# A change to a kernel

A Trainium2 kernel in raw Bass. Each change is traced through the code before it is run; then its result is given, and at the end why.

## The inputs

The reference program's inputs, by name, type and shape:

~~~text
L0_attn_x: float32 [4, 512, 256]
L0_attn_Wx: float32 [512, 256]
L0_attn_Wz: float32 [512, 256]
L0_attn_WB: float32 [8192, 256]
L0_attn_WC: float32 [8192, 256]
L0_attn_Wdt: float32 [64, 256]
L0_attn_Wlam: float32 [64, 256]
L0_attn_Wth: float32 [4096, 256]
L0_attn_A_log: float32 [64]
L0_attn_Bn_w: float32 [128]
L0_attn_Cn_w: float32 [128]
L0_attn_B_bias: float32 [64, 128]
L0_attn_C_bias: float32 [64, 128]
L0_attn_Wout: float32 [256, 512]
L0_ffn_Wr: float32 [64, 256]
L0_ffn_Wg: float32 [64, 256, 96]
L0_ffn_Wu: float32 [64, 256, 96]
L0_ffn_Wd: float32 [64, 96, 256]
~~~

## The kernel

This version passes the check below. Parts that the changes do not touch are left out, as marked.

~~~python
from contextlib import ExitStack, nullcontext
import numpy as np
import concourse.bass as bass
from concourse import mybir
F32 = mybir.dt.float32
F32R = mybir.dt.float32r
I32, U32 = mybir.dt.int32, mybir.dt.uint32
ALU = mybir.AluOpType
ACT = mybir.ActivationFunctionType
AX_X = mybir.AxisListType.X
P = 128
BATCH, SEQ, D = 4, 512, 256
SG = 2
KD = D // P
NE, NI, TOPK = 64, 96, 8
TT = SEQ // P
RT = SG * TT
NH2 = BATCH // SG
NRB = 2 * NE
LB = NRB + NE
HEAD = NE // 2
# ... lines 22 to 24 left out
SLOTS = LB * P
NH, HP, NS = 64, 8, 128
NP = NH // 2
CL = 64
NC = SEQ // CL
# ... lines 30 to 40 left out
class Signal:
    def __init__(self, every, ctx, nc, name, ahead=0, unit=1):
        self.sem, self.first, self.unit = ctx.enter_context(nc.semaphore(name)), 1 + ahead, unit
        every.append(self)
    def at(self, n):
        return n * self.unit + self.first
# ... lines 47 to 54 left out
def build(nc, x_in, w_gu, w_down, w_router, w_att, w_x, w_z, w_dtl, w_dth, a_log, w_out, bias_in, norm_w_in,
          rank_in, ident_in, cst_in, out):
    with ExitStack() as ctx:
# ... lines 58 to 60 left out
        def arr(name):
            return Signal(signals, ctx, nc, name, unit=16)
        def soft(name):
            return Signal(signals, ctx, nc, name, ahead=-1, unit=16)
# ... lines 65 to 89 left out
        before, every = sb("before", [P, P], F32R), sb("every", [P, P], F32R)
        col = sb("col", [P, 2])
        idx = sb("idx", [P, NH2 * RT * TOPK], U32)
        w8 = sb("w8", [P, NH2 * RT, TOPK])
        owner = sb("owner", [1, NRB], I32)
        need = sb("need", [1, NE // 4 + NH2], I32)
        rest0 = sb("rest0", [P, NE])
        full0, own0 = sb("full0", [P, 1]), sb("own0", [P, 1])
        keep = sb("keep", [P, RT, D])
        ic = [sb(f"ic{i}", [P, 1], U32) for i in range(2)]
        with ExitStack() as ffn_ctx:
# ... lines 101 to 104 left out
            top, slot8 = sb("top", [P, RT, TOPK]), sb("slot8", [P, RT, TOPK])
# ... lines 106 to 110 left out
            xt = [keep, sb("xt1", [P, RT, D])]
            rank_raw = xt[1][:, :, :].rearrange("p t d -> p (t d)")[:, 0:2 * P + 2]
            xg = [xh[:, :, :].bitcast(F32).rearrange("p k (b d) -> p (k b) d", d=D), xl[:, :, :].bitcast(F32).rearrange("p k (b d) -> p (k b) d", d=D),
                  sb("xg2", [P, 4, D])]
            slot, nth, fourth = (sb(n, [P, RT * TOPK]) for n in ("slot", "nth", "fourth"))
            wd = [sb(f"wd{i}", [NI, D]) for i in range(NWD)]
# ... lines 117 to 119 left out
            ys = [sb(f"ys{i}", [P, 4, D]) for i in range(NYS)]
            acc = [sb(f"acc{i}", [P, D]) for i in range(2)]
# ... lines 122 to 127 left out
            rows_of = lambda a: [a[:, i, j * D:(j + 1) * D] for i in range(KD) for j in range(SEQ // D)]
            flat = lambda a: a[:, :, :].rearrange("p t n -> p (t n)")
            yk = [[a[:, k, :] for k in range(TOPK)] for a in xt] + [
                rows_of(xc) + rows_of(sq), rows_of(xc1) + rows_of(sq1), rows_of(xn1) + [flat(a)[:, i * D:(i + 1) * D] for a in (lg, ex) for i in range(2)]]
        xd, yd = (nc.dram_tensor(n, [SLOTS, D], F32, kind="Internal").ap() for n in ("xd", "yd"))
# ... lines 133 to 153 left out
        wb_raw, th_raw = keep[:, 0:4, :].rearrange("p t d -> p (t d)"), sb("th_raw", [P, D])
        acc4, ykq = keep[:, 4:8, :], sb("ykq", [P, D])
# ... lines 156 to 161 left out
        neg_a = sb("neg_a", [NH, 1])
        bias = sb("bias", [P, NP, 4])
        norm_w = sb("norm_w", [P, 4])
        stdr = decay_t[0:36, :, :, :].rearrange("p k q a -> p (k q a)")
        NORM_ROWS = slice(28, 36)
        rc_in, rc = sb("rc_in", [P, 32]), sb("rc", [P, 32])
        dks = [xc[:, i, :] for i in range(2)]
        m1, own = sq[:, 0, :], sq[:, 1, :]
        cinv = sq[:, 0, 0:TT * NH].rearrange("p (t n) -> p t n", t=TT)
        one, cum = sb("one", [P, 1]), sb("cum", [P, SEQ])
        ones = one[:, :].to_broadcast([P, SEQ])
        ytmp = cum[0:CL, 0:SEQ // 2]
        afr = ths
        dth = rot[0][0:NH, 0, :]
        alpha = rot[0][0:NH, 1, :]
        alpha0 = rot[0][0:NH, 2, :]
        dect = rot[0][0:NH, 3, :]
        hrow = rot[1][0:NH, 0:3, :].rearrange("p a b -> p (a b)")[:, 0:ROWW]
        dtk = tmp[:, 0, :].rearrange("p (s t n) -> p s t n", s=2, t=TT)
        lamk = tmp[:, 1, :].rearrange("p (s t n) -> p s t n", s=2, t=TT)
        gam = tmp[:, 2, 0:TT * NH].rearrange("p (t n) -> p t n", t=TT)
        oml = tmp[:, 2, TT * NH:].rearrange("p (t n) -> p t n", t=TT)
        dlt = tmp[:, 3, 0:TT * NH].rearrange("p (t n) -> p t n", t=TT)
        coef = tmp[:, 3, TT * NH:].rearrange("p (t n) -> p t n", t=TT)
        silu_z = [sq4[:, f, :] for f in range(KI)]
        gated = rot[1]
        row_dram = nc.dram_tensor("row_dram", [NP, 2, ROWW], F32, kind="Internal").ap()
# ... lines 189 to 195 stand in the diff
        e_init, e_phase = ev("e_init"), ev("e_phase")
        e_mean, e_xc, e_sq, e_var, e_std, e_rstd, e_xn, e_xh, e_xl = (
            ev(n) for n in "e_mean e_xc e_sq e_var e_std e_rstd e_xn e_xh e_xl".split())
        e_lg, e_sub, e_ex, e_chain, e_mask, e_rank, e_tc, e_row = (
            ev(n) for n in "e_lg e_sub e_ex e_chain e_mask e_rank e_tc e_row".split())
        e_idx, e_owner, e_w8, e_xtT, e_xt = (ev(n) for n in "e_idx e_owner e_w8 e_xtT e_xt".split())
        e_xgT, e_xe, e_gu, e_sl, e_hh, e_hTm, e_hT, e_dn, e_ys = (
            ev(n) for n in "e_xgT e_xe e_gu e_sl e_hh e_hTm e_hT e_dn e_ys".split())
        e_cm, e_aT = ev("e_cm"), ev("e_aT")
        e_xo = ev("e_xo")
        def unread(e, dst, n):
            for _ in range(n):
                e.matmul(dst.rearrange("p (t n) -> p t n", n=P), before[:, :], every[:, :].unsqueeze(1).to_broadcast([P, TT, P]), start=True, stop=True)
        def end_phase(e, n, turning=0):
            e.drain().then_inc(e_phase.sem, 1)
            unread(e, bank[2][:, :], turning)
            e.wait_ge(e_phase.sem, e_phase.at(5 * (n + 1)))
            e.nop(nofuse=True)
        def stream(s):
            if isinstance(s, int):
                return lambda k: xs[:, s, k, :]
            return lambda k: xs[:, bass.ds(s, 1), k, :].rearrange("p a t -> p (a t)")
        e_rb = ev("e_rb")
        LN_TILES = [(xc, sq, xn, xh, xl, std, rstd, bank[2], bank[3]),
                    (xc1, sq1, xn1, None, None, std1, rstd1, bank[4], bank[5])]
        def layernorm_pe(e, r, streams, turning=False):
# ... lines 222 to 233 left out
            for r, x, xc, sq, xn, h, l, std, rstd, mb, vb in runs:
                unread(e, bank[6][:, :], 1 if turning else 0)
                e.wait_ge(e_rstd.sem, e_rstd.at(r + 1))
                for t in range(TT):
                    ins = e.matmul(mb[:, t * P:(t + 1) * P], rstd[:, t:t + 1].to_broadcast([P, P]), ident[:, :], start=True, stop=True)
# ... lines 239 to 276 left out
        def route_pe(e, g, h, r):
# ... lines 278 to 297 left out
            for t in range(RT - 1):
                n = RT - 1 - t
                e.matmul(rkb[:, (t + 1) * NE:].rearrange("p (t n) -> p t n", n=NE), every[:, :],
                         chosen[:, t, :].unsqueeze(1).to_broadcast([P, n, NE]), start=False, stop=t == RT - 2, skip_group_check=True)
# ... lines 302 to 313 left out
        e_mt, e_sct, e_land = ev("e_mt"), ev("e_sct"), ev("e_land")
# ... lines 315 to 317 left out
        def match_dve(e, g, h, i):
            k = i // 3
            if i % 3 == 0:
                slots = slot8[:, :, k:k + 1].to_broadcast([P, RT, NE])
# ... lines 322 to 327 left out
            e.wait_ge(e_mt.sem, e_mt.at(g * 3 * TOPK + i + 1))
        def route_dve(e, g, h, r):
# ... lines 330 to 338 left out
            wide = lambda a: a[:, :].unsqueeze(2).to_broadcast([P, RT, NE])
            per_expert = lambda a: a[:, :].unsqueeze(1).to_broadcast([P, RT, NE])
# ... lines 341 to 358 left out
            step(e.tensor_tensor_scan(part_of[:, :], col[:, 1:2].to_broadcast([P, NE]), col[:, 1:2].to_broadcast([P, NE]),
                                      float(NRB - 1), ALU.mult, ALU.add))
# ... lines 361 to 368 left out
            step(e.tensor_tensor_scan(cumb[:, :], col[:, 1:2].to_broadcast([P, NE]), nblk[:, :], 0.0, ALU.mult, ALU.add))
            if h == 0:
# ... lines 371 to 377 left out
                step(e.tensor_scalar(needf[:, :], part_of[0:1, 3:NE:4], full0[0:1, 0:1], float(NRB - 1), ALU.subtract, ALU.is_gt))
                e.tensor_scalar(need[:, 0:NE // 4], needf[:, :], 1.0, float(e_sct.at(2 * (g // NH2) + 1)), ALU.mult, ALU.add)
# ... lines 380 to 397 left out
            step(e.tensor_scalar(nth[:, :], slot[:, :], float(HEAD * P), float(NE * P), ALU.is_ge, ALU.mult))
            step(e.tensor_scalar(fourth[:, :], slot[:, :], float(NRB * P), -float((NRB + NE - HEAD) * P), ALU.is_ge, ALU.mult))
            step(e.tensor_tensor(slot[:, :], slot[:, :], nth[:, :], ALU.add))
            step(e.tensor_tensor(slot[:, :], slot[:, :], fourth[:, :], ALU.add))
            for part, rows in ((nth, P), (fourth, 4 * P)):
                step(e.tensor_scalar(part[:, :], slot[:, :], 1.0 / rows, -0.5 + 0.5 / rows, ALU.mult, ALU.add))
# ... lines 404 to 407 left out
            e.scalar_tensor_tensor(per_half(idx, h, RT * TOPK), slot[:, :], 4.0, fourth[:, :], ALU.mult, ALU.add).then_inc(e_idx.sem, 1)
            step(e.tensor_scalar(last_group[:, :], cumb[0:1, NE - 1:NE], -float(HEAD), 0.0, ALU.add, ALU.max))
            step(e.tensor_scalar(last_group[:, :], last_group[:, :], 0.25, 0.5 - 0.125, ALU.mult, ALU.add))
            step(e.tensor_scalar(last_group[:, :], last_group[:, :], MAGIC, None, ALU.add))
            e.tensor_scalar(need[:, NE // 4 + h:NE // 4 + h + 1], last_group[:, :], -MAGIC,
                            float(e_land.at(LB // 4 * (g // NH2) + (HEAD + NE) // 4)), ALU.add, ALU.add)
            step(e.tensor_scalar(past[:, :], cumb[:, :], col[:, 0:1], None, ALU.is_le))
            step(e.tensor_reduce(ecol[:, :], past[:, :], AX_X, ALU.add))
            if h == 0:
                e.scalar_tensor_tensor(own0[:, :], ecol[:, :], float(NE), ecol[:, :], ALU.is_lt, ALU.mult).then_inc(e_tc.sem, 1)
            else:
                e.tensor_tensor(ecol[:, :], ecol[:, :], own0[:, :], ALU.max).then_inc(e_tc.sem, 1)
            for i in range(3 * TOPK if h == 0 else 0):
                match_dve(e, g, h, i)
                if i == 2:
                    owner_dve(e, g, h)
            if h == 1:
                owner_dve(e, g, h)
            e.nop(nofuse=True).then_inc(e_w8.sem, 1)
            assert n[0] <= CHAIN
            for _ in range(CHAIN - n[0]):
                e.sem_inc(e_chain.sem, 1)
        GI = {0: 0, 2: 1, 3: 2}
        def scattered(e, h, c):
            if h == 1:
                e.wait_ge(a_sc.sem, a_sc.at(RT * TOPK * (c + 1)))
            for i in range(2 if h == 0 else 0):
                e.wait_ge(a_sp[i].sem, a_sp[i].at(RT * TOPK // 2 * (c + 1)))
        def scatter_pool(e, g, t):
            h = g % NH2
# ... lines 438 to 444 stand in the diff
        def gather_pool(e, g, t):
            h, v = g % NH2, GI[g]
            if t == 0:
                if g == 0:
                    e.wait_ge(e_land.sem, e_land.at(NRB // 4))
                else:
                    e.wait_ge(e_land.sem, e.value_load(need[0:1, NE // 4 + h:NE // 4 + h + 1], min_val=e_land.at((LB + HEAD + NE) // 4),
                                                       max_val=e_land.at(2 * LB // 4)))
                    e.nop(nofuse=True)
                scattered(e, 0, g // NH2)
                e.wait_ge(e_mt.sem, e_mt.at((g // NH2 + 1) * NH2 * 3 * TOPK))
            u = v * RT + t
            if u >= RING:
                e.wait_ge(e_cm.sem, e_cm.at((u - RING + 1) * TOPK))
            for k in range(TOPK):
                c = (h * RT + t) * TOPK + k
                e.indirect_dma_start(yk[u % RING][k], None, yd[0:NRB * P, :] if h == 0 else yd, bass.IndirectOffsetOnAxis(idx[:, c:c + 1], 0)).then_inc(a_yk[u % RING * 2 + k * 2 // TOPK].sem, 16)
        def combine_dve(e, g, t, k):
            h, u = g % NH2, GI[g] * RT + t
            w = w8[:, h * RT + t, k:k + 1]
            if k % (TOPK // 2) == 0:
                s = a_yk[u % RING * 2 + k * 2 // TOPK]
                e.wait_ge(s.sem, s.at((u // RING + 1) * (TOPK // 2)))
            if k == 0:
                if u >= 2:
                    e.wait_ge(e_aT.sem, e_aT.at(u - 1))
                e.tensor_scalar(acc[u % 2][:, :], yk[u % RING][k], w, None, ALU.mult).then_inc(e_cm.sem, 1)
            else:
                e.wait_ge(e_cm.sem, e_cm.at(u * TOPK + k))
                e.scalar_tensor_tensor(acc[u % 2][:, :], yk[u % RING][k], w, acc[u % 2][:, :], ALU.mult, ALU.add).then_inc(e_cm.sem, 1)
        def token_pe(e, g, t):
            u = GI[g] * RT + t
            e.wait_ge(e_cm.sem, e_cm.at((u + 1) * TOPK))
            e.wait_ge(e_xo.sem, e_xo.at(u))
            for m in range(KD):
                ins = e.transpose(aTb[:, m * P:(m + 1) * P], acc[u % 2][:, m * P:(m + 1) * P], ident[:, :])
            ins.then_inc(e_aT.sem, 1)
        def token_dve(e, g, t):
            u, s, c = GI[g] * RT + t, (g % NH2) * SG + t // TT, slice(t % TT * P, t % TT * P + P)
            e.wait_ge(e_aT.sem, e_aT.at(u + 1))
            e.tensor_tensor(xs[:, s, :, c], xs[:, s, :, c], aTb[:, 0:D].rearrange("p (m c) -> p m c", m=KD), ALU.add).then_inc(e_xo.sem, 1)
        part = lambda n: n - HEAD if HEAD <= n < HEAD + NE else None
        listed = lambda n: n if n < HEAD else n - NE
        tile_end = lambda t: NRB + LATE + TOPK * (t + 1)
        def blocks_pe(e, c):
            B = c * LB
            def owners(n):
                if part(n) is not None:
                    return [part(n) + i for i in range(4)]
                e.load(pe_regs, owner[0:1, listed(n):listed(n) + 4])
                return [e.snap(v, min_val=0, max_val=NE - 1) for v in pe_regs]
            def x_in_feature_rows(n):
                f = (B + n) // 4
                if n % 4 == 0:
                    e.wait_ge(a_xg[f % NXG].sem, a_xg[f % NXG].at(f // NXG + 1))
                if B + n >= 2:
                    e.wait_ge(e_xe.sem, e_xe.at(B + n - 1))
                for k in range(KD):
                    ins = e.transpose(xTb[n % 2][:, k * P:(k + 1) * P], xg[f % NXG][:, n % 4, k * P:(k + 1) * P], ident[:, :])
                ins.then_inc(e_xgT.sem, 1)
            def gate_up(n, v):
                e.wait_ge(e_xe.sem, e_xe.at(B + n + 1))
                if B + n >= 2:
                    e.wait_ge(e_hh.sem, e_hh.at(B + n - 1))
                for k in range(KD):
                    w = wgu[:, v, k, :] if isinstance(v, int) else wgu[:, bass.ds(v, 1), k, :].rearrange("p a c -> p (a c)")
                    ins = e.matmul(gub[n % 2][:, 0:NI2], xgT[n % 2][:, k, :], w, start=k == 0, stop=k == KD - 1)
                ins.then_inc(e_gu.sem, 1)
            def h_in_rows(n):
                e.wait_ge(e_hh.sem, e_hh.at(B + n + 1))
                e.wait_ge(e_hT.sem, e_hT.at(B + n))
                e.transpose(hTb[0:NI, 0:P], hh[n % 2][:, :], ident[:, :]).then_inc(e_hTm.sem, 1)
            def down(n):
                e.wait_ge(e_hT.sem, e_hT.at(B + n + 1))
                e.wait_ge(a_wd[n % NWD].sem, a_wd[n % NWD].at((B + n) // NWD + 1))
                if B + n >= 2:
                    e.wait_ge(e_ys.sem, e_ys.at(B + n - 1))
                e.matmul(dnb[n % 2][:, 0:D], hT[n % 2][:, :], wd[n % NWD][:, :], start=True, stop=True).then_inc(e_dn.sem, 1)
            e.wait_ge(e_owner.sem, e_owner.at(NH2 * (c + 1)))
            e.wait_ge(e_w8.sem, e_w8.at(NH2 * (c + 1)))
            e.wait_ge(e_xt.sem, e_xt.at(4 * NH2 * (c + 1)))
            e.wait_ge(a_wgu.sem, a_wgu.at(4 * (c + 1)))
            v = owners(0)
            x_in_feature_rows(0)
            for n in range(LB + 2):
                if n + 1 < LB:
                    x_in_feature_rows(n + 1)
                if n < LB:
                    gate_up(n, v[n % 4])
                if 0 <= n - 1 < LB:
                    h_in_rows(n - 1)
                if n >= 2:
                    down(n - 2)
                if n % 4 == 3 and n + 1 < LB:
                    v = owners(n + 1)
                for t in range(RT - 2):
                    if n == tile_end(t) + 3:
                        token_pe(e, NH2 * c, t)
            for t in range(RT - 2, RT):
                token_pe(e, NH2 * c, t)
        def blocks_act(e, c):
            B = c * LB
            def feature_rows(n):
                e.wait_ge(e_xgT.sem, e_xgT.at(B + n + 1))
                if B + n >= 2:
                    e.wait_ge(e_gu.sem, e_gu.at(B + n - 1))
                e.activation(xgT[n % 2][:, :, :].rearrange("p k c -> p (k c)"), xTb[n % 2][:, 0:D], ACT.Copy).then_inc(e_xe.sem, 1)
            def gate(n):
                e.wait_ge(e_gu.sem, e_gu.at(B + n + 1))
                if B + n >= 2:
                    e.wait_ge(e_hh.sem, e_hh.at(B + n - 1))
                e.activation(sg[n % 2][:, :], gub[n % 2][:, 0:NI], ACT.Silu).then_inc(e_sl.sem, 1)
            def y_out(n):
                e.wait_ge(e_dn.sem, e_dn.at(B + n + 1))
                f = (B + n) // 4
                if n % 4 == 0:
                    e.wait_ge(a_ys[f % NYS].sem, a_ys[f % NYS].at(f // NYS))
                e.activation(ys[f % NYS][:, n % 4, :], dnb[n % 2][:, 0:D], ACT.Copy).then_inc(e_ys.sem, 1)
            feature_rows(0)
            for n in range(LB + 2):
                if n + 1 < LB:
                    feature_rows(n + 1)
                if n < LB:
                    gate(n)
                if n >= 2:
                    y_out(n - 2)
        def blocks_dve(e, c):
            B = c * LB
            def hidden(n):
                e.wait_ge(e_sl.sem, e_sl.at(B + n + 1))
                if B + n >= 2:
                    e.wait_ge(e_hTm.sem, e_hTm.at(B + n - 1))
                e.tensor_tensor(hh[n % 2][:, :], sg[n % 2][:, :], gub[n % 2][:, NI:NI2], ALU.mult).then_inc(e_hh.sem, 1)
            def hidden_rows(n):
                e.wait_ge(e_hTm.sem, e_hTm.at(B + n + 1))
                if B + n >= 2:
                    e.wait_ge(e_dn.sem, e_dn.at(B + n - 1))
                e.tensor_copy(hT[n % 2][:, :], hTb[0:NI, 0:P]).then_inc(e_hT.sem, 1)
            for n in range(LB + 2):
                if n < LB:
                    hidden(n)
                if 0 <= n - 1 < LB:
                    hidden_rows(n - 1)
                if 4 <= n < 4 + 3 * TOPK:
                    match_dve(e, NH2 * c + 1, 1, n - 4)
                i = n - NRB - LATE
                if 0 <= i and n < LB:
                    combine_dve(e, NH2 * c, i // TOPK, i % TOPK)
                for t in range(RT - 2):
                    if n == tile_end(t) + 5:
                        token_dve(e, NH2 * c, t)
            for i in range(LB - NRB - LATE, RT * TOPK):
                combine_dve(e, NH2 * c, i // TOPK, i % TOPK)
                if i % TOPK == TOPK - 1:
                    token_dve(e, NH2 * c, i // TOPK)
        LATE = 10
        by_four = lambda a, m: a[4 * P * m:4 * P * (m + 1), :].rearrange("(p b) d -> p (b d)", b=4)
        def blocks_sp(e, c):
            B = c * LB
            def owners(n):
                if part(n) is not None:
                    return [part(n) + i for i in range(4)]
                e.load(sp_regs[0:4], owner[0:1, listed(n):listed(n) + 4])
                return [e.snap(v, min_val=0, max_val=NE - 1) for v in sp_regs[0:4]]
            def load_x(q):
                r = B // 4 + q
                if q == 0:
                    scattered(e, 0, c)
                if q < HEAD // 4:
                    e.wait_ge(e_sct.sem, e.value_load(need[0:1, q:q + 1], min_val=e_sct.at(2 * c + 1), max_val=e_sct.at(2 * c + 2)))
                    e.nop(nofuse=True)
                if q == HEAD // 4:
                    e.wait_ge(e_sct.sem, e_sct.at(2 * c + 2))
                if r >= NXG:
                    e.wait_ge(e_xgT.sem, e_xgT.at(4 * (r - NXG + 1)))
                e.dma_start(xg[r % NXG][:, :, :].rearrange("p b d -> p (b d)"), by_four(xd, q)).then_inc(a_xg[r % NXG].sem, 16)
            def load_down(n, v):
                if B + n >= NWD:
                    e.wait_ge(e_dn.sem, e_dn.at(B + n - NWD + 1))
                e.dma_start(wd[n % NWD][:, :], w_down[v] if isinstance(v, int) else w_down[bass.ds(v, 1), :, :].rearrange("a i d -> (a i) d")).then_inc(a_wd[n % NWD].sem, 16)
            def store_y(q):
                r = B // 4 + q
                e.wait_ge(e_ys.sem, e_ys.at(4 * (r + 1)))
                e.dma_start(by_four(yd, q), ys[r % NYS][:, :, :].rearrange("p b d -> p (b d)")).then_inc(a_ys[r % NYS].sem, 16)
            def landed(q):
# ... lines 630 to 636 stand in the diff
            load_down(1, v[1])
            if c == 0:
                e.wait_ge(e_w8.sem, e_w8.at(NH2))
            load_x(0)
            load_x(1)
            for n in range(LB + 4):
                if n + 2 < LB:
                    if n % 4 == 2:
                        v = owners(n + 2)
                    load_down(n + 2, v[(n + 2) % 4])
                if n % 4 == 2 and n >= 6:
                    store_y(n // 4 - 1)
                if n % 4 == 1 and n >= 13:
                    landed(n // 4 - 3)
                if n % 4 == 0 and n + 8 < LB:
                    load_x(n // 4 + 2)
            for q in range(LB // 4 - 2, LB // 4):
                landed(q)
        def ffn_pe(e, c, r):
            for h in range(c, NH2):
                route_pe(e, h + NH2 * c, h, h * SG + r)
            blocks_pe(e, c)
            for t in range(RT if c else 0):
                token_pe(e, NH2 * c + 1, t)
        def ffn_act(e, c, r):
            for h in range(c, NH2):
                route_act(e, h + NH2 * c, h, h * SG + r)
            blocks_act(e, c)
        def ffn_dve(e, c, r):
            for h in range(c, NH2):
                route_dve(e, h + NH2 * c, h, h * SG + r)
            blocks_dve(e, c)
            for t in range(RT if c else 0):
                for k in range(TOPK):
                    combine_dve(e, NH2 * c + 1, t, k)
                token_dve(e, NH2 * c + 1, t)
        def ffn_pool(e, c):
            for t in range(RT if c == 0 else 0):
                scatter_pool(e, NH2 * c, t)
            e.sem_inc(e_sct.sem, 1)
            for t in range(RT):
                scatter_pool(e, NH2 * c + 1, t)
            scattered(e, 1, c)
            e.sem_inc(e_sct.sem, 1)
            for t in range(RT):
                gather_pool(e, NH2 * c, t)
            for t in range(RT if c else 0):
                gather_pool(e, NH2 * c + 1, t)
            if c == 0:
                for i in range(NYS):
                    e.wait_ge(a_ys[i].sem, a_ys[i].at((LB // 4 - i + NYS - 1) // NYS))
        def ffn_sp(e, c):
# ... lines 689 to 696 stand in the diff
        gathers = lambda b: isinstance(b, int)
        def index_pool(e, n, q, j, first):
            c = bass.ds(first + q, 1) if not isinstance(first + q, int) else slice(first + q, first + q + 1)
            e.tensor_copy(ic[j % 2][:, :], idx[:, c]).then_inc(e_ic.sem, 1)
            e.wait_ge(e_ic.sem, e_ic.at(n + 1))
            e.nop(nofuse=True)
        def gather_turn_pool(e, b, n, q, j):
            e.wait_ge(e_gc.sem, e_gc.at(n))
            e.nop(nofuse=True)
            index_pool(e, n, q, j, RT * TOPK + b * NP)
            e.indirect_dma_start(ykq[:, :], None, yd, bass.IndirectOffsetOnAxis(ic[j % 2][:, 0:1], 0)).then_inc(a_gk.sem, 16)
        def gather_turn_dve(e, b, n, q, it, j):
            tile = bass.ds(it >> 1, 1) if not isinstance(it, int) else slice(it >> 1, (it >> 1) + 1)
            w = w8[:, :, :].rearrange("p t k -> p (t k)")
            c = RT * TOPK + b * NP + q
            w = w[:, c:c + 1] if isinstance(c, int) else w[:, bass.ds(c, 1)]
            acc = acc4[:, tile, :].rearrange("p a d -> p (a d)")
            e.wait_ge(e_az.sem, e_az.at(b + 1))
            e.wait_ge(a_gk.sem, a_gk.at(n + 1))
            e.nop(nofuse=True)
            e.scalar_tensor_tensor(acc, ykq[:, :], w, acc, ALU.mult, ALU.add).then_inc(e_gc.sem, 1)
        def tokens_pe(e, b):
            e.wait_ge(e_gc.sem, e_gc.at((b + 1) * NP))
            for t in range(TT):
                for m in range(KD):
                    c = (t % 2 * KD + m) * P
                    ins = e.transpose(bank[6 + t // 2][:, c:c + P], acc4[:, t, m * P:(m + 1) * P], ident[:, :])
            ins.then_inc(e_tk.sem, 1)
        def tokens_dve(e, b):
            e.wait_ge(e_tk.sem, e_tk.at(b + 1))
            for i in range(2):
                x = xs[:, SG + b, :, i * 2 * P:(i + 1) * 2 * P].rearrange("p m (t c) -> p m t c", t=2)
                e.tensor_tensor(x, x, bank[6 + i][:, :].rearrange("p (t m c) -> p m t c", t=2, m=KD), ALU.add)
        def stage_act(e, b, n, q, it, j):
            tile = (b - SG) * TT + (it >> 1)
            e.wait_ge(a_sp[j % 2].sem, a_sp[j % 2].at(RT * TOPK // 2 + (b - SG) * (NP // 2) + it * 2 + j // 2))
            e.nop(nofuse=True)
            e.activation(stage[j % 2][:, :], keep[:, bass.ds(tile, 1), :].rearrange("p a d -> p (a d)"), ACT.Copy).then_inc(e_xst.sem, 1)
        def scatter_turn_pool(e, b, n, q, it, j):
            e.wait_ge(a_sp[j % 2].sem, a_sp[j % 2].at(RT * TOPK // 2 + (b - SG) * (NP // 2) + it * 2 + j // 2))
            e.nop(nofuse=True)
            index_pool(e, n, q, j, (b - SG) * NP)
# ... lines 739 to 751 stand in the diff
        a_wb, a_th = [arr(f"a_wb{i}") for i in range(2)], [arr(f"a_th{i}") for i in range(2)]
        a_aw, a_tw = arr("a_aw"), arr("a_tw")
        a_wbr, a_thr = arr("a_wbr"), arr("a_thr")
        a_wst, a_tst = [arr(f"a_wst{i}") for i in range(2)], [arr(f"a_tst{i}") for i in range(2)]
        e_wbh, e_wbs, e_thh, e_ths = (ev(n) for n in "e_wbh e_wbs e_thh e_ths".split())
        is_first = lambda b: isinstance(b, int) and b == 0
        pair_of = lambda a, q: a[q] if isinstance(q, int) else a[bass.ds(q, 1)].rearrange(
            "a p w -> (a p) w" if len(a.shape) == 3 else "a p h w -> (a p) h w")
        e_th, e_tu, e_cum = ev("e_th", 1), ev("e_tu"), ev("e_cum")
        e_rnd, e_nfr, e_afr, e_cs = ev("e_rnd"), ev("e_nfr"), ev("e_afr"), ev("e_cs")
        e_xb, e_xcc = ev("e_xb"), ev("e_xcc", 2)
        e_t, e_R, e_D, e_xw, e_xp = ev("e_t", 6), ev("e_R"), ev("e_D"), ev("e_xw"), ev("e_xp")
        e_G, e_M, e_bte, e_bt = ev("e_G"), ev("e_M", 1), ev("e_bte"), ev("e_bt", 4)
        e_S, e_H, e_Y, e_yev = ev("e_S", 1), ev("e_H", 2), ev("e_Y", 3), ev("e_yev")
        e_pj, e_X, e_ssm, e_sr = ev("e_pj", 4), ev("e_X", 2), ev("e_ssm", 1), ev("e_sr")
        e_rl, e_p1, e_p2, e_p3, e_p4, e_p5, e_pc = (ev(n) for n in "e_rl e_p1 e_p2 e_p3 e_p4 e_p5 e_pc".split())
        e_z, e_sz, e_yT, e_gt, e_o = (ev(n) for n in "e_z e_sz e_yT e_gt e_o".split())
        W = [bank[4], bank[5], bank[6], bank[7]]
        XBANK = [bank[0], bank[1]]
        SSB, YB = bank[2], bank[3]
        pair_w = lambda w, i, k: [w[:, hl, (i * KD + k) * P:(i * KD + k + 1) * P] for hl in range(2)]
        xpair = [(xh[:, k, :], xl[:, k, :]) for k in range(KD)]
        y4 = lambda a: a.rearrange("p (k h d) -> p k h d", k=NC, h=4)
        Y_of = YB[:, 0:SEQ // 2]
        xbanks = [bank[3], W[3], W[0], W[1]]
        def prep_pe(e, b, r):
# ... lines 778 to 791 left out
            first = None if is_first(b) else (b - 1) * (NP // 2) + 1
            A_pe(e, b * NP, 0, first, [0, 1, 2])
            unread(e, bank[2][:, :], 16)
            A_pe(e, b * NP, 0, first, [3])
            A_pe(e, b * NP + 1, 1, first, [0, 1])
            ss_pe(e, b * NP, 0)
            A_pe(e, b * NP + 1, 1, first, [2, 3])
# ... lines 799 to 809 left out
            T_pe(e, b * NP, 0, first)
# ... lines 811 to 813 left out
        def prep_act(e, b):
# ... lines 815 to 844 left out
            src = W[2][CL:P, :].rearrange("p (k a q) -> p k q a", k=NC, a=2)
            e.activation(decay_t[CL:P, :, :, :], src, ACT.Copy).then_inc(e_p3.sem, 1)
# ... lines 847 to 855 left out
        def prep_dve(e, b):
# ... lines 857 to 892 left out
            e.tensor_copy(end_rows[:, :, 2:NC], ends.unsqueeze(1).to_broadcast([NH, 2 * HP, NC - 2])).then_inc(e_p4.sem, 1)
# ... lines 894 to 901 left out
            wide = lambda a, t: a[:, t, :].unsqueeze(2).to_broadcast([P, NH, HP])
            for t in range(TT):
# ... lines 904 to 908 left out
                src = xbanks[t][:, :].rearrange("p (n d) -> p n d", n=NH)
                ins = e.tensor_tensor(x1[:, :, t, :], src, wide(coef, t), ALU.mult)
# ... lines 911 to 961 left out
        def attn_load_sp(e, b):
            wb_load_sp(e, b, 0, 0)
            th_load_sp(e, b, 0, 0)
            for dst, src in ((wx_sb, w_x), (wdtl_sb, w_dtl), (wdth_sb, w_dth),
                             (bias, bias_in), (norm_w, norm_w_in), (neg_a, a_log)):
                e.dma_start(dst[:], src).then_inc(a_aw.sem, 16)
# ... lines 968 to 1006 left out
        def row_sp(e, dst, q, cols, sem):
            for a in range(2):
                src = row_dram[q] if isinstance(q, int) else row_dram[bass.ds(q, 1)].rearrange("a r w -> (a r) w")
                half = slice(CL * a, CL * a + CL)
                e.dma_start(dst[half, :], src[a:a + 1, cols].to_broadcast([CL, cols.stop - cols.start])).then_inc(sem, 16)
# ... lines 1012 to 1063 left out
        def ss_pe(e, m, j):
# ... lines 1065 to 1067 left out
            for eo in range(2):
                for ty in range(2):
                    first = 30 - 28 * (1 - ty) - 2 * (j % 2)
                    ins = e.matmul(SSB[32 * ty:32 * ty + 32, :], one_hot[:, first:first + 32], sq4[:, 2 * ty + eo, :],
# ... lines 1072 to 1100 left out
        def R_sp3(e, gm, par):
# ... lines 1102 to 1105 left out
            for a in range(2):
                src = rr_dram[par].rearrange("(g a) t -> a g t", a=2)[a:a + 1]
                e.dma_start(rr_bc[par][CL * a:CL * a + CL, :, :], src.to_broadcast([CL, 4, SEQ])).then_inc(a_rr[par].sem, 16)
        def F_dve1(e, n, j, cnt):
# ... lines 1110 to 1113 left out
            for ty, dst in ((0, e_xb), (1, e_xcc)):
                r = rr_bc[par][:, 2 * ty + j % 2, :]
                both = xbc[j][:, 2 * ty:2 * ty + 2, :]
                e.tensor_tensor(both, both, r.unsqueeze(1).to_broadcast([P, 2, SEQ]), ALU.mult).then_inc(dst.sem, 1)
        def F_dve2(e, n, j, cnt):
# ... lines 1119 to 1125 left out
            dend = dk.rearrange("p (c w) -> p c w", w=CL)[:, :, CL - 1:CL].to_broadcast([P, 2 * TT, PW])
            e.scalar_tensor_tensor(xwp[p2][:, :].rearrange("p (c w) -> p c w", w=PW), dend, constant("last_row"),
                                             x1p[j][:, :].rearrange("p (c w) -> p c w", w=PW), ALU.add, ALU.mult).then_inc(e_xw.sem, 1)
        def F_dve3(e, n, j, q, types):
# ... lines 1130 to 1135 left out
            for ty in types:
                bias_of = lambda i: bias[:, bass.ds(q, 1) if not isinstance(q, int) else slice(q, q + 1), i:i + 1].rearrange("p a c -> p (a c)")
                for o, i in ((R, 2 * ty), (tmp, 2 * ty + 1)):
                    ins = e.scalar_tensor_tensor(o[:, 2 * ty:2 * ty + 2, :], X[:, i, :].unsqueeze(1).to_broadcast([P, 2, SEQ]),
# ... lines 1140 to 1150 left out
        def own_pool(e, n, q):
# ... lines 1152 to 1155 left out
            e.tensor_tensor(blocks(own), constant("diag_mask").unsqueeze(1).to_broadcast([P, 2 * TT, CL]), r.unsqueeze(2).to_broadcast([P, 2 * TT, CL]), ALU.mult).then_inc(e_own.sem, 1)
# ... lines 1157 to 1160 left out
        def XP_act(e, n, j, q):
            e.wait_ge(e_Y.sem, e_Y.at(n - 3))
            for dst, src in ((x1p, x1),):
                v = src[:, bass.ds(2 * q, 2) if not isinstance(q, int) else slice(2 * q, 2 * q + 2), :, :]
# ... lines 1165 to 1243 left out
        def Y_dve(e, p, q2, n, nfr_done):
# ... lines 1245 to 1249 left out
            dec = dec.rearrange("p k q a -> p k (q a)").unsqueeze(3).to_broadcast([CL, NC, 4, HP])
# ... lines 1251 to 1258 left out
        def in_turn(j, first, last):
# ... lines 1260 to 1263 left out
            K = not (first and j == 0)
            return T, A, SS, RG, K
        def turn_pe(e, b, it, first, last):
            N, Q, NB = b * NP + it * UN, it * UN, NP // UN
            for j in range(UN):
                n, q, p, jp = N + j, Q + j, N + j - 1, (j - 1) % UN
                T, A, SS, RG, K = in_turn(j, first, last)
                ac = None if is_first(b) else (b - 1) * (NP // 2) + it * 2 + (j + 3) // 2 + 1
                tc = None if is_first(b) else (b - 1) * (NP // 2) + it * 2 + (j + 2) // 2 + 1
                Y = not (first and j < 2)
# ... lines 1274 to 1299 left out
        def turn_act(e, b, it, first, last):
            N, Q, NB = b * NP + it * UN, it * UN, NP // UN
            for j in range(UN):
                n, q, p, jp = N + j, Q + j, N + j - 1, (j - 1) % UN
                T, A, SS, RG, K = in_turn(j, first, last)
# ... lines 1305 to 1307 left out
                if not (first and j == 0):
# ... lines 1309 to 1333 left out
        def turn_pool(e, b, it, first, last):
            N, Q, NB = b * NP + it * UN, it * UN, NP // UN
            for j in range(UN):
                n, q, p, jp = N + j, Q + j, N + j - 1, (j - 1) % UN
                T, A, SS, RG, K = in_turn(j, first, last)
# ... lines 1339 to 1350 left out
        def turn_dve(e, b, it, first, last):
            N, Q, NB = b * NP + it * UN, it * UN, NP // UN
            for j in range(UN):
                n, q, p, jp = N + j, Q + j, N + j - 1, (j - 1) % UN
                T, A, SS, RG, K = in_turn(j, first, last)
# ... lines 1356 to 1363 left out
                if j % 2 == 1 and not (first and j == 1):
# ... lines 1365 to 1378 left out
        def turn_sp(e, b, it, first, last):
            N, Q, NB = b * NP + it * UN, it * UN, NP // UN
            for j in range(UN):
                n, q, p, jp = N + j, Q + j, N + j - 1, (j - 1) % UN
                T, A, SS, RG, K = in_turn(j, first, last)
# ... lines 1384 to 1543 left out
        def start_signals(e, n):
            for v in signals[n::5]:
                if v.first:
                    e.sem_inc(v.sem, v.first)
# ... lines 1548 to 1583 left out
                    end_phase(e, SG + 1)
                with (nullcontext(scan) if scan < SG else e.Fori(SG, BATCH)) as b:
                    layernorm_act(e, b + ln_run(scan), [stream(b)], b)
                    prep_act(e, b)
                    pairs_act(e, b)
                    end_phase(e, b + 1 + scan // SG)
            ffn_act(e, 1, LNF + BATCH)
            end_phase(e, BATCH + 2)
        @block.gpsimd
        def _(e):
            start_signals(e, 2)
            e.memset(mean_w[:, :], 1.0 / D)
            e.memset(xn[:, :, SEQ:], 0.0)
            e.memset(eps_nm[:, :], EPS_NORM)
            e.memset(magic[:, :], MAGIC)
            e.memset(half_pi[:, :], float(np.pi / 2))
            e.memset(eps_ln[:, :], EPS_LN).then_inc(e_init.sem, 1)
            ffn_pool(e, 0)
            end_phase(e, 0)
            for scan in range(SG + 1):
                if scan == SG:
                    end_phase(e, SG + 1)
                with (nullcontext(scan) if scan < SG else e.Fori(SG, BATCH)) as b:
                    pairs_pool(e, b)
                    end_phase(e, b + 1 + scan // SG)
            ffn_pool(e, 1)
            end_phase(e, BATCH + 2)
# ... lines 1611 to 1617 stand in the diff
            end_phase(e, 0)
            for scan in range(SG + 1):
                if scan == SG:
                    route_dve(e, NH2, 0, LNF + SG)
                    end_phase(e, SG + 1)
                with (nullcontext(scan) if scan < SG else e.Fori(SG, BATCH)) as b:
                    layernorm_dve(e, b + ln_run(scan), [stream(b)], b)
                    e.wait_ge(a_aw.sem, a_aw.at(6 * (b + 1)))
                    prep_dve(e, b)
                    pairs_dve(e, b)
                    tail_dve(e, b, b)
                    end_phase(e, b + 1 + scan // SG)
            ffn_dve(e, 1, LNF + BATCH)
            end_phase(e, BATCH + 2)
        @block.sync
        def _(e):
            start_signals(e, 4)
            sp_regs.extend(e.alloc_register(n) for n in ("sp_owner0", "sp_owner1", "sp_owner2", "sp_owner3", "sp_need"))
            e.dma_start(rank_raw[:, :], rank_in).then_inc(a_const.sem, 16)
            e.dma_start(ident[:, :], ident_in).then_inc(a_const.sem, 16)
            e.dma_start(wr_sb[:, :, :], w_router).then_inc(a_const.sem, 16)
            e.dma_start(cst[:, :], cst_in).then_inc(a_const.sem, 16)
# ... lines 1640 to 1646 stand in the diff
                if scan == SG:
                    end_phase(e, SG + 1)
                with (nullcontext(scan) if scan < SG else e.Fori(SG, BATCH)) as b:
                    attn_load_sp(e, b)
                    early_sp(e, b)
                    prep_sp(e, b)
                    pairs_sp(e, b)
                    end_phase(e, b + 1 + scan // SG)
            ffn_sp(e, 1)
            for s in range(BATCH):
                e.wait_ge(e_xo.sem, e_xo.at(RT + (s // SG * SG + SG) * TT))
                e.dma_start(seq_of(out, s), xs[:, s]).then_inc(a_out.sem, 16)
            e.wait_ge(a_out.sem, a_out.at(BATCH))
            end_phase(e, BATCH + 2)
def feature_major(w):
    return np.ascontiguousarray(w.reshape(-1, P, w.shape[1]).transpose(1, 0, 2))
def arrays_of(a):
    x = a["L0_attn_x"].transpose(0, 2, 1).reshape(BATCH, KD, P, SEQ).transpose(0, 2, 1, 3)
    gate_up = np.concatenate([a["L0_ffn_Wg"], a["L0_ffn_Wu"]], axis=2)
    p = np.arange(P)
    rank = np.concatenate([p[:, None] < p[None], np.ones((P, P)), p[:, None], np.ones((P, 1))], axis=1).astype(np.float32)
    def tiles(w, eo):
        w = w.reshape(NP, 2, -1, eo, D).transpose(0, 3, 4, 1, 2).reshape(NP, eo, KD, P, P)
        return w.transpose(0, 3, 1, 2, 4)
    bc = np.concatenate([tiles(a["L0_attn_WB"], 2), tiles(a["L0_attn_WC"], 2)], axis=2).reshape(NP, P, BCW)
    th = tiles(a["L0_attn_Wth"], 1).reshape(NP, P, THW)
    per_row = lambda v: v.reshape(NP, 2, NS // 2, 2).transpose(1, 2, 0, 3).reshape(P, NP, 2)
# ... lines 1674 to 1704 left out
def kernel(**inputs):
# ... lines 1706 to 1714 left out
    return np.ascontiguousarray(got.transpose(0, 3, 2, 1).reshape(BATCH, SEQ, D))
~~~

## The check

Each version is built for the chip and then run in the instruction-level simulator with its race detector on. The run must end, and the outputs must be finite and agree with the reference within bounds. A version can fail by a data race, a semaphore race, a deadlock, NaN or inf, wrong values, a read of memory that it has not written, or a refusal by the build. The simulator fills memory that was never written with NaN and refuses most reads of bytes that still belong to an earlier tile. The race detector takes semaphore waits and drains, with what follows from them, as order. Queue order serves between TensorE's matmuls and transposes, except in the row-tile case below; on another engine it does not order a compute instruction's write after an earlier compute instruction's read, whatever the distance. It also counts as data races, when nothing orders them, two engines on one PSUM bank and 32-partition quadrant, reads included; two matmuls from different row tiles of one tiling mode into one bank and quadrant; and two Pool instructions in which different Q7 cores both read or both write the same 16 partitions, the cores being counted from each operand's start partition. A wait on an engine's compute instruction covers its earlier compute instructions. Most reads of SBUF or PSUM bytes last written under another tensor's name are refused, padding included.

## Change 1, to the kernel above

~~~diff
--- before.py
+++ after.py
@@ -189,7 +189,7 @@
         rr_dram = [nc.dram_tensor(f"rr_dram{i}", [8, SEQ], F32, kind="Internal").ap() for i in range(2)]
         a_const, a_x = arr("a_const"), arr("a_x")
         a_wgu, a_out = arr("a_wgu"), arr("a_out")
-        a_zf, a_sc = [arr(f"a_zf{i}") for i in range(NH2)], soft("a_sc")
+        a_sc = soft("a_sc")
         a_sp = [soft(f"a_sp{i}") for i in range(2)]
         a_xg, a_wd, a_ys = ([arr(f"{n}{i}") for i in range(c)] for n, c in (("a_xg", NXG), ("a_wd", NWD), ("a_ys", NYS)))
         a_yk = [soft(f"a_yk{i}") for i in range(2 * RING)]
@@ -438,7 +438,6 @@
             if t == 0:
                 e.wait_ge(e_idx.sem, e_idx.at(g + 1))
                 e.wait_ge(e_xt.sem, e_xt.at(4 * (g + 1)))
-                e.wait_ge(a_zf[h].sem, a_zf[h].at(8 - 4 * h))
             for k in range(TOPK):
                 c = (h * RT + t) * TOPK + k
                 e.indirect_dma_start(xd[0:NRB * P, :] if h == 0 else xd, bass.IndirectOffsetOnAxis(idx[:, c:c + 1], 0), xt[h][:, t, :], None).then_inc((a_sp[k % 2] if h == 0 else a_sc).sem, 16)
@@ -630,7 +629,6 @@
                 r = B // 4 + q
                 e.wait_ge(a_ys[r % NYS].sem, a_ys[r % NYS].at(r // NYS + 1))
                 e.sem_inc(e_land.sem, 1)
-            e.wait_ge(a_zf[1].sem, a_zf[1].at(4))
             e.wait_ge(e_owner.sem, e_owner.at(NH2 * (c + 1)))
             v = owners(0)
             load_down(0, v[0])
@@ -689,8 +687,6 @@
             for i in range(4):
                 n = slice(i * NE // 4, (i + 1) * NE // 4)
                 e.dma_start(wgu[:, n], w_gu[:, n]).then_inc(a_wgu.sem, 16)
-            if c == 0:
-                zero_fill_sp(e, 1, 1)
             blocks_sp(e, c)
         e_gc, e_ic, e_az, e_tk, e_xst = (ev(n) for n in "e_gc e_ic e_az e_tk e_xst".split())
         a_gk = soft("a_gk")
@@ -739,13 +735,6 @@
             e.wait_ge(e_xst.sem, e_xst.at(n - SG * NP + 1))
             e.nop(nofuse=True)
             e.indirect_dma_start(xd[0:NRB * P, :], bass.IndirectOffsetOnAxis(ic[j % 2][:, 0:1], 0), stage[j % 2][:, :], None).then_inc(a_sp[j % 2].sem, 16)
-        def zero_fill_sp(e, h, w):
-            n = NE // 4
-            for first in ((0, NE) if h == 0 else (NRB,)):
-                rows = xd[first * P:(first + NE) * P, :].rearrange("(p b) d -> p (b d)", p=P)
-                for i in range(4):
-                    src = xg[2][:, 0:w, :].rearrange("p a d -> p (a d)").unsqueeze(1).to_broadcast([P, n // w, w * D])
-                    e.dma_start(rows[:, i * n * D:(i + 1) * n * D].rearrange("p (b d) -> p b d", d=w * D), src).then_inc(a_zf[h].sem, 16)
         a_r1, a_r2, a_roww = arr("a_r1"), arr("a_r2"), arr("a_roww")
         a_rr = [arr(f"a_rr{i}") for i in range(2)]
         a_dt, a_al, a_end = [arr(f"a_dt{i}") for i in range(2)], [arr(f"a_al{i}") for i in range(2)], [arr(f"a_end{i}") for i in range(4)]
@@ -1611,7 +1600,6 @@
         @block.vector
         def _(e):
             start_signals(e, 3)
-            e.memset(xg[2][:, :, :], 0.0)
             e.memset(top[:, :, :], 0.0).then_inc(e_init.sem, 1)
             e.wait_ge(e_init.sem, e_init.at(3))
             ffn_dve(e, 0, 0)
@@ -1640,7 +1628,6 @@
             for s in range(BATCH):
                 e.dma_start(xs[:, s], seq_of(x_in, s)).then_inc(a_x.sem, 16)
             e.wait_ge(e_init.sem, e_init.at(3))
-            zero_fill_sp(e, 0, 4)
             ffn_sp(e, 0)
             end_phase(e, 0)
             for scan in range(SG + 1):
~~~

### Trace

1. The diff, hunk by hunk.
- Signals: `a_zf` (two DMA semaphores) goes; `a_sc` keeps its name.
- `scatter_pool`: the wait on `a_zf[h]` before the first scatter goes.
- `blocks_sp`: the wait `a_zf[1].at(4)` before `owners(0)` goes.
- `ffn_sp`: `zero_fill_sp(e, 1, 1)` at c == 0 goes, so rows from NRB*P on of `xd` are not filled.
- `zero_fill_sp` itself goes.
- Vector block: `e.memset(xg[2][:, :, :], 0.0)` goes.
- Sync block: `zero_fill_sp(e, 0, 4)` goes, so rows 0 to 2*NE*P of `xd` are not filled.

2. What the fill covered. NE = 64, NRB = 128, LB = 192, SLOTS = 192 * 128 = 24576 rows. For h = 0 `first` is 0 and 64, rows 0 to 16383; for h = 1 `first` is 128, rows 16384 to 24575. Together that is all of `xd`. `xd` is declared `kind="Internal"`, so nothing outside the kernel writes it.

3. Who else writes `xd`? `scatter_pool` writes one row per (token, k). One half has RT = SG * TT = 2 * 4 = 8 tiles of 128 tokens with TOPK = 8: 8 * 128 * 8 = 8192 rows. Two halves write 16384 rows at most. `scatter_turn_pool` writes later, in the scan over b from SG, so it falls after phase 0. Before the first FFN's reads at c = 0 only `scatter_pool` for g = 0 and g = 1 writes.

4. How many rows does c = 0 read? `blocks_sp` calls `load_x(0)`, `load_x(1)`, then `load_x(n // 4 + 2)` at n % 4 == 0 while n + 8 < 192. At n = 0 that is q = 2; at n = 96, q = 26; at n = 180, q = 47 (188 < 192). So q runs 0 to 47. Each reads `by_four(xd, q)`, rows 512q to 512q + 511: 48 * 512 = 24576 rows, unconditionally. Of these at most 16384 have been scattered into, so at least 8192 are never written, whatever the routing is.

5. Question: could some other construct bound the load to the filled rows? The DMA source is `by_four(xd, q)`, `a[4 * P * m:4 * P * (m + 1), :]` with static m, whole block groups. The `need` value loads in `load_x` only choose a count for `e_sct`; they skip no load. So the unwritten rows are read into `xg[r % NXG]`.

6. Question: is every load within bounds and is its target written? Target `xg` is NXG buffers of [P, 4, D]; the list has three. The DMA writes all of it, so dropping the memset of `xg[2]` leaves no unwritten SBUF read by itself: q = 2 writes `xg[2]` before the transposes of n = 8 to 11. The earlier reader of that memset was the fill source only. That removal closes.

7. Which unwritten rows come first? The layout by expert is partly in left-out lines, but the printed parts say: blocks with HEAD <= n < HEAD + NE belong to expert n - HEAD by fixed assignment, others to `owner`. An expert's block of 128 rows is full only if enough tokens chose it. A half gives 8192 choices over 64 experts, 128 on average, so blocks are in general partly filled. The group where this first shows cannot be fixed from the page; its existence follows from the count in step 4.

8. What happens to those bytes? The checker fills unwritten memory with NaN. The DMA copies NaN rows into `xg`. Next `x_in_feature_rows` does `e.transpose(xTb[...], xg[...][:, n % 4, ...], ident)`. The Trainium skill says a PE transpose is a matmul with transpose mode on, the data one operand and the identity the other. `feature_rows` copies to `xgT`, and `gate_up` multiplies it by `wgu`. A slot is one output row of that product, since `xgT` is the stationary operand with slots as columns; so a NaN slot would stay in its own row of `gub`.

9. Does the NaN stay in its row further on? `hidden` is elementwise by row. `h_in_rows` transposes `hh` to `hTb`: in pure movement each slot becomes a column; as a real product by the identity, 0 * NaN would spread down a contraction. `down` uses `hT` as stationary, so slots remain output rows. `y_out` and `store_y` put them in `yd`. The gathers by `idx` read only slots that hold a token, so under pure movement the final outputs would carry no NaN from a pad row. That explains why the fill might look droppable.

10. Does that save the change? The check names NaN or inf as a failure and also the read of memory the version has not written. The load in step 4 is such a read of DRAM: the source rows have no writer at all at c = 0. Whether the simulator refuses it at the DMA, or reports the NaN at the DMA or the first instruction that consumes it, is one fault with two names. The simulator "fills memory that was never written with NaN", which for an Internal DRAM tensor means values rather than ownership; refusal is stated for bytes that belong to another tile or name.

11. Removed ordering, tested separately. `a_zf[h]` ordered the fill before the scatter, a write after write on `xd`. With the fill gone there is no earlier writer at c = 0, so no race follows. Scatter to load at c = 0 is ordered by `scattered(e, 0, c)` plus `e_sct`: after the g = 1 scatters `scattered(e, 1, c)` precedes the second `e.sem_inc(e_sct.sem, 1)`. `load_x` for q < 8 waits on a `need` value of at least `e_sct.at(1)`, and q = 8 waits for `e_sct.at(2)`. The `a_zf[1]` wait in `blocks_sp` guarded `xg[2]` as fill source against q = 2; the fill is gone.

12. Was `a_zf` carrying any other order? `e_init.at(3)` still counts three: pool's `eps_ln`, vector's `top` and one from a left-out line; the removed memset bore no increment, so the count is unchanged. Sync still waits for it. `start_signals` walks `signals[n::5]`, so two fewer entries only shift which engine seeds which signal; the seeded values are each signal's own `first`. The number of semaphores falls. Remaining names: no `a_zf` use is left in the printed text. No hang follows.

13. Could the values alone go wrong finitely at c = 1? At c = 1 pad rows hold stale x from c = 0 scatters or still NaN; selected slots are rewritten. That is behind the c = 0 read and does not decide.

14. Weighing. The certain fault is at c = 0: 24576 rows of `xd` are loaded and at most 16384 have been written. On every schedule the unwritten rows come in as NaN and go through the transposes, matmuls, Silu and `yd`. Races and deadlock close in steps 11 and 12. The forecast is failure on NaN met on the way, with the never-written read as the rival name for the same fault.

Verdict before the run: it produces NaN or inf (chance of passing: 4 in 100).

### Result

The version produced NaN or inf.

~~~text
NonfiniteError: xd has 66304 nan elements, 50.5859375%
~~~

## Why change 1 failed

Another version passed the same check. Against the failing version (the hunks that bear on the fault; 4 others are left out):

~~~diff
--- before.py
+++ after.py
@@ -189,7 +189,8 @@
         rr_dram = [nc.dram_tensor(f"rr_dram{i}", [8, SEQ], F32, kind="Internal").ap() for i in range(2)]
         a_const, a_x = arr("a_const"), arr("a_x")
         a_wgu, a_out = arr("a_wgu"), arr("a_out")
-        a_sc = soft("a_sc")
+        a_yz = arr("a_yz")
+        a_zf, a_sc = [arr(f"a_zf{i}") for i in range(NH2)], soft("a_sc")
         a_sp = [soft(f"a_sp{i}") for i in range(2)]
         a_xg, a_wd, a_ys = ([arr(f"{n}{i}") for i in range(c)] for n, c in (("a_xg", NXG), ("a_wd", NWD), ("a_ys", NYS)))
         a_yk = [soft(f"a_yk{i}") for i in range(2 * RING)]
@@ -438,18 +439,17 @@
             if t == 0:
                 e.wait_ge(e_idx.sem, e_idx.at(g + 1))
                 e.wait_ge(e_xt.sem, e_xt.at(4 * (g + 1)))
+                e.wait_ge(a_zf[h].sem, a_zf[h].at(8 - 4 * h))
             for k in range(TOPK):
                 c = (h * RT + t) * TOPK + k
                 e.indirect_dma_start(xd[0:NRB * P, :] if h == 0 else xd, bass.IndirectOffsetOnAxis(idx[:, c:c + 1], 0), xt[h][:, t, :], None).then_inc((a_sp[k % 2] if h == 0 else a_sc).sem, 16)
         def gather_pool(e, g, t):
             h, v = g % NH2, GI[g]
             if t == 0:
-                if g == 0:
-                    e.wait_ge(e_land.sem, e_land.at(NRB // 4))
-                else:
-                    e.wait_ge(e_land.sem, e.value_load(need[0:1, NE // 4 + h:NE // 4 + h + 1], min_val=e_land.at((LB + HEAD + NE) // 4),
-                                                       max_val=e_land.at(2 * LB // 4)))
-                    e.nop(nofuse=True)
+                done = g // NH2 * LB
+                e.wait_ge(e_land.sem, e.value_load(need[0:1, NE // 4 + h:NE // 4 + h + 1], min_val=e_land.at((done + HEAD + NE) // 4),
+                                                   max_val=e_land.at((done + LB) // 4)))
+                e.nop(nofuse=True)
                 scattered(e, 0, g // NH2)
                 e.wait_ge(e_mt.sem, e_mt.at((g // NH2 + 1) * NH2 * 3 * TOPK))
             u = v * RT + t
@@ -629,6 +634,8 @@
                 r = B // 4 + q
                 e.wait_ge(a_ys[r % NYS].sem, a_ys[r % NYS].at(r // NYS + 1))
                 e.sem_inc(e_land.sem, 1)
+            e.wait_ge(a_zf[1].sem, a_zf[1].at(4))
+            e.wait_ge(a_yz.sem, a_yz.at(1))
             e.wait_ge(e_owner.sem, e_owner.at(NH2 * (c + 1)))
             v = owners(0)
             load_down(0, v[0])
@@ -687,6 +694,10 @@
             for i in range(4):
                 n = slice(i * NE // 4, (i + 1) * NE // 4)
                 e.dma_start(wgu[:, n], w_gu[:, n]).then_inc(a_wgu.sem, 16)
+            if c == 0:
+                zero_fill_sp(e, 1, 1)
+                rows = yd[(HEAD + NE) * P:NRB * P, :].rearrange("(p b) d -> p (b d)", p=P)
+                e.dma_start(rows.rearrange("p (b d) -> p b d", d=D), xg[2][:, 0:1, :].to_broadcast([P, NRB - HEAD - NE, D])).then_inc(a_yz.sem, 16)
             blocks_sp(e, c)
         e_gc, e_ic, e_az, e_tk, e_xst = (ev(n) for n in "e_gc e_ic e_az e_tk e_xst".split())
         a_gk = soft("a_gk")
@@ -735,6 +746,13 @@
             e.wait_ge(e_xst.sem, e_xst.at(n - SG * NP + 1))
             e.nop(nofuse=True)
             e.indirect_dma_start(xd[0:NRB * P, :], bass.IndirectOffsetOnAxis(ic[j % 2][:, 0:1], 0), stage[j % 2][:, :], None).then_inc(a_sp[j % 2].sem, 16)
+        def zero_fill_sp(e, h, w):
+            n = NE // 4
+            for first in ((0, NE) if h == 0 else (NRB,)):
+                rows = xd[first * P:(first + NE) * P, :].rearrange("(p b) d -> p (b d)", p=P)
+                for i in range(4):
+                    src = xg[2][:, 0:w, :].rearrange("p a d -> p (a d)").unsqueeze(1).to_broadcast([P, n // w, w * D])
+                    e.dma_start(rows[:, i * n * D:(i + 1) * n * D].rearrange("p (b d) -> p b d", d=w * D), src).then_inc(a_zf[h].sem, 16)
         a_r1, a_r2, a_roww = arr("a_r1"), arr("a_r2"), arr("a_roww")
         a_rr = [arr(f"a_rr{i}") for i in range(2)]
         a_dt, a_al, a_end = [arr(f"a_dt{i}") for i in range(2)], [arr(f"a_al{i}") for i in range(2)], [arr(f"a_end{i}") for i in range(4)]
@@ -1600,6 +1618,7 @@
         @block.vector
         def _(e):
             start_signals(e, 3)
+            e.memset(xg[2][:, :, :], 0.0)
             e.memset(top[:, :, :], 0.0).then_inc(e_init.sem, 1)
             e.wait_ge(e_init.sem, e_init.at(3))
             ffn_dve(e, 0, 0)
@@ -1628,6 +1647,7 @@
             for s in range(BATCH):
                 e.dma_start(xs[:, s], seq_of(x_in, s)).then_inc(a_x.sem, 16)
             e.wait_ge(e_init.sem, e_init.at(3))
+            zero_fill_sp(e, 0, 4)
             ffn_sp(e, 0)
             end_phase(e, 0)
             for scan in range(SG + 1):
~~~

`xd` is declared `kind="Internal"`, so only the kernel writes it. The change removes `zero_fill_sp` with both its calls, the memset of `xg[2]` that it copied from, and the `a_zf` waits. At c = 0 only `scatter_pool` remains as a writer before the loads: two halves of 8 tiles x 128 tokens x 8 choices, at most 16384 of 24576 rows. `load_x` still copies all 48 groups through `by_four(xd, q)`, without condition.

The message fits one group: 66304 / 0.505859375 = 131072 elements = 512 rows x 256. The NaN rows number 66304 / 256 = 259, so 253 were written. The message names only the tensor.

The deciding rule is the check's: memory never written is filled with NaN, and a float32 DRAM tensor such as `xd`, loaded before it is written, fails on that NaN. The repair restores the zeros, the fill calls, and the waits that put the scatter after the fill. That cures it, since every row then has a value.

On a chip those rows hold whatever bytes were there. Token slots are gathered only through `idx`, and `gate_up` and `down` keep each slot in its own row. Whether non-finite bytes would spread through the identity transposes is not settled here, so harm is unclear.

The trace in hindsight. The forecast was right. Step 4 decided it: 48 x 512 = 24576 rows read against at most 16384 written, and the recount agrees. A false statement, in step 14: "the unwritten rows come in as NaN and go through the transposes, matmuls, Silu and `yd`". The message names `xd` itself, so the check likely stopped at the load. Step 10 had left that place open, and the result settles it: the fault is reported as NaN, not as a refused read. Step 9's idea of why the fill looks droppable is a guess. Steps 6 and 12 lean on left-out lines, for NXG and for the third `e_init` increment. No second fault was named.

To carry over. When a change drops the zero fill of a DRAM scratch tensor, count the rows that scatters write against the rows that unconditional loads read; padding rows that no result uses are still read.
